# A change to a kernel

A Trainium2 kernel in raw Bass. Each change is traced through the code before it is run; then its result is given, and at the end why.

## The inputs

From the reference program:

~~~python
kernel_name = 'mk_seq_postln_d1_jaxref_r4_69a562'
_drawn_inputs = setup_inputs
def setup_inputs(seed: int=0):
    np.random.seed(seed)
    _w = jnp.asarray
    def _L0_attn_setup():
        import jax, jax.numpy as jnp
        import numpy as np
        B, L, D = (2, 512, 256)
        H, HD = (16, 64)
        LD = 64
        key = jax.random.key(seed)
        ks = jax.random.split(key, 6)
        s = lambda fan_in: 1.0 / np.sqrt(fan_in)
        x_bld = jax.random.normal(ks[0], (B, L, D), dtype=jnp.float32)
        Wq = jax.random.normal(ks[1], (D, H, HD), dtype=jnp.float32) * s(D)
        Wkv_down = jax.random.normal(ks[2], (D, LD), dtype=jnp.float32) * s(D)
        Wk_up = jax.random.normal(ks[3], (LD, H, HD), dtype=jnp.float32) * s(LD)
        Wv_up = jax.random.normal(ks[4], (LD, H, HD), dtype=jnp.float32) * s(LD)
        Wout = jax.random.normal(ks[5], (H, HD, D), dtype=jnp.float32) * s(H * HD)
        return {'x_bld': x_bld, 'Wq': Wq, 'Wkv_down': Wkv_down, 'Wk_up': Wk_up, 'Wv_up': Wv_up, 'Wout': Wout}
    _L0_attn_in = _L0_attn_setup()
    def _L0_ffn_setup():
        import math
        import jax, jax.numpy as jnp
        import numpy as np
        CAPACITY_FACTOR = 1.25
        key = jax.random.key(seed)
        ks = jax.random.split(key, 5)
        B, S, H, F, E = (4, 1024, 256, 256, 32)
        scale_in = 1.0 / math.sqrt(H)
        scale_mid = 1.0 / math.sqrt(F)
        return {'x': jax.random.normal(ks[0], (B, S, H), dtype=jnp.float32), 'w_router': jax.random.normal(ks[1], (H, E), dtype=jnp.float32) * scale_in, 'w_gate': jax.random.normal(ks[2], (E, H, F), dtype=jnp.float32) * scale_in, 'w_up': jax.random.normal(ks[3], (E, H, F), dtype=jnp.float32) * scale_in, 'w_down': jax.random.normal(ks[4], (E, F, H), dtype=jnp.float32) * scale_mid}
    _L0_ffn_in = _L0_ffn_setup()
    _d = {'L0_attn_x_bld': _L0_attn_in['x_bld'], 'L0_attn_Wq': _L0_attn_in['Wq'], 'L0_attn_Wkv_down': _L0_attn_in['Wkv_down'], 'L0_attn_Wk_up': _L0_attn_in['Wk_up'], 'L0_attn_Wv_up': _L0_attn_in['Wv_up'], 'L0_attn_Wout': _L0_attn_in['Wout'], 'L0_ffn_w_router': _L0_ffn_in['w_router'], 'L0_ffn_w_gate': _L0_ffn_in['w_gate'], 'L0_ffn_w_up': _L0_ffn_in['w_up'], 'L0_ffn_w_down': _L0_ffn_in['w_down']}
    _x0 = _d['L0_attn_x_bld']
    _d['L0_attn_x_bld'] = jax.random.normal(jax.random.fold_in(jax.random.key(seed), 1), (8, 1024, 256), dtype=_x0.dtype)
    del _x0
    return _d
def setup_inputs(seed=0):
    import zlib
    import numpy as np
    out = dict(_drawn_inputs(seed))
    spreads = {}
    factors = {}
    for name, (base, spread) in spreads.items():
        noise = np.random.default_rng([zlib.crc32(name.encode()), seed]).standard_normal(out[name].shape)
        drawn = base * np.exp(spread * noise) if base else spread * noise
        out[name] = jnp.asarray(drawn.astype(out[name].dtype))
    for name, factor in factors.items():
        out[name] = (out[name] * factor).astype(out[name].dtype)
    return out
~~~

## The kernel

This version passes the check below. Parts that the changes do not touch are left out, as marked.

~~~python
import math
from contextlib import ExitStack
import numpy as np
import concourse.bass as bass
from concourse import mybir
ALU = mybir.AluOpType
ACT = mybir.ActivationFunctionType
AX = mybir.AxisListType
F32 = mybir.dt.float32
F32R = mybir.dt.float32r
BF16 = mybir.dt.bfloat16
I32 = mybir.dt.int32
P = 128
BANK = 512
EPS = 1e-5
MASKED = -1e30
FAR = 2.0 ** 22
def build_layer(nc, x, Wq, Wkv, Wk_up, Wv_up, Wout, w_router, w_gate, w_up, w_down, out):
    B, L, D = x.shape
    _, H, HD = Wq.shape
    LD = Wkv.shape[1]
    E, _, F = w_gate.shape
    T = B * L
    C = int(math.ceil(1.25 * T / E))
    NT = L // P
    NPAIR = H // 2
    KD = D // P
    KF = F // P
    HPB = BANK // P
    assert HD == 64 and LD == 64 and KD == 2 and KF == 2 and NT == 8 and D == 256 and C <= BANK
    SLOTS = E * C
    W = D + 2
    GATE, TOKEN = D, D + 1
    BLOCKS = [(r, min(P, C - r)) for r in range(0, C, P)]
    NB = len(BLOCKS)
    AHEAD = 8
    assert E % AHEAD == 0
    PAIRS = B * NPAIR
    NSLOT = 12
    SLOT = [(0, j) for j in range(HPB)] + [(1, j) for j in range(NT)]
    first_query = lambda t: P * max(0, SLOT[t][1] - HPB * SLOT[t][0])
    on_diagonal = lambda t: SLOT[t][1] >= HPB * SLOT[t][0]
# ... lines 43 to 50 stand in the diff
    NADD = 11
    ADDS_OF = [2, 2, 3, 4, 5, 5, 6, 7, 8, 9, 10, 11]
    slots_x = nc.dram_tensor("slots_x", [SLOTS, W], F32, kind="Internal").ap()
    x_tiles = x.rearrange("b (t p) d -> b p t d", p=P)
    out_tiles = out.rearrange("b (t p) d -> b p t d", p=P)
    out_rows = out.rearrange("b l d -> (b l) d")
    with ExitStack() as ctx:
        def sb(name, shape, dt=F32, stack=ctx):
            return stack.enter_context(nc.sbuf_tensor(name, shape, dt))
        def sem(name):
            return ctx.enter_context(nc.semaphore(name))
        turned_ps = [ctx.enter_context(nc.psum_tensor(f"turned_ps{i}", [P, 2, BANK], F32)) for i in range(2)]
        row_ps = [ctx.enter_context(nc.psum_tensor(f"row_ps{i}", [P, BANK], F32)) for i in range(2)]
        value_ps = ctx.enter_context(nc.psum_tensor("value_ps", [P, BANK], F32))
        misc_ps = ctx.enter_context(nc.psum_tensor("misc_ps", [P, BANK], F32))
        ident = sb("ident", [P, P])
# ... lines 67 to 71 left out
        attn = ExitStack()
# ... lines 73 to 79 left out
        x_in = [sb(f"x_in{i}", [P, NT, D], F32, attn) for i in range(2)]
# ... lines 81 to 85 left out
        fold_hi = sb("fold_hi", [P, KD, NPAIR * P], F32R, attn)
        fold_lo = sb("fold_lo", [P, KD, NPAIR * P], F32R, attn)
        fold_v = sb("fold_v", [P, NPAIR, D], F32, attn)
# ... lines 89 to 91 left out
        sums = [sb(f"sums{c}", [P, 2, BANK], F32, attn) for c in range(2)]
# ... lines 93 to 95 left out
        sums_cols = sb("sums_cols", [P, BANK], F32, attn)
# ... lines 97 to 99 left out
        x1 = sb("x1", [P, NT, W], F32, attn)
        x1T = sb("x1T", [P, KD, L], F32, attn)
# ... lines 102 to 105 left out
        wkv2 = sb("wkv2", [P, KD, 2 * LD], F32, attn)
        wkv_hi = sb("wkv_hi", [P, KD, 2 * LD], F32R, attn)
        wkv_lo = sb("wkv_lo", [P, KD, 2 * LD], F32R, attn)
        wr = sb("wr", [P, KD, E], F32, attn)
        logit = sb("logit", [P, NT, E], F32, attn)
# ... lines 111 to 118 left out
        at = [0]
        def carve(cols):
            at[0] += cols
            return room[:, at[0] - cols:at[0]]
        wq_in = carve(KD * H * HD).rearrange("p (k n) -> p k n", k=KD)
        wqT = carve(NPAIR * D)
        wk_in = carve(H * HD)
        wv_in = carve(H * HD)
# ... lines 127 to 138 stand in the diff
        ex_y = sb("ex_y", [P, 4, NB, D], F32, tail)
        neg_mean = sb("neg_mean", [P, 4 * NB], F32, tail)
# ... lines 141 to 147 stand in the diff
        misc_full = sem("misc_full")
        misc_free = sem("misc_free")
        x_loaded = [sem(f"x_loaded{i}") for i in range(2)]
        wkv_split = sem("wkv_split")
        fold_hi_done = sem("fold_hi_done")
# ... lines 153 to 157 left out
        max_done = sem("max_done")
# ... lines 159 to 183 left out
        ex_loaded = [sem(f"ex_loaded{i}") for i in range(AHEAD)]
# ... lines 185 to 188 left out
        ex_h_ready = [sem(f"ex_h_ready{f}") for f in range(KF)]
        ex_y_full = sem("ex_y_full")
        ex_y_free = [sem(f"ex_y_free{i}") for i in range(2)]
# ... lines 192 to 209 stand in the diff
            if gp:
                late[3].append(("sums", gp - 1, 1))
# ... lines 212 to 236 left out
        for gp in range(PAIRS):
# ... lines 238 to 242 left out
        def wait_full(eng, use):
            if use in FIRST:
                eng.wait_ge(first_full, FIRST[use] + 1)
                return first_bank(FIRST[use])
            eng.wait_ge(misc_full, MISC[use] + 1)
            return misc_ps[:, :]
        def free_of(use):
            return first_free[FIRST[use] % 4] if use in FIRST else misc_free
        def wait_emptied(eng, use):
            if use in FIRST:
                eng.wait_ge(first_free[FIRST[use] % 4], FIRST[use] // 4 + 1)
            else:
                eng.wait_ge(misc_free, MISC[use] + 1)
# ... lines 256 to 258 left out
        NCONST = 17
# ... lines 260 to 278 stand in the diff
                for h in range(2):
                    sp.dma_start(q_max[0:LD, c, h, :].bitcast(F32), q_hl[gp % 2][h * LD:(h + 1) * LD, h, cols].bitcast(F32)
                                 ).then_inc(q_max_loaded[c], 16)
                wait_emptied(sp, ("maxT", gp, c))
# ... lines 283 to 285 left out
            for gp in range(PAIRS):
                b, p = divmod(gp, NPAIR)
                if gp:
                    sp.wait_ge(turned_full, NSLOT * gp)
                load_q_max(gp, 1)
# ... lines 291 to 296 stand in the diff
                if b and p == 3 and b + 1 < B:
                    sp.wait_ge(alone_stored, 16 * b)
                    sp.dma_start(x_in[(b + 1) % 2][:, :, :], x_tiles[b + 1]).then_inc(x_loaded[(b + 1) % 2], 16)
            sp.wait_ge(alone_ready, B)
            sp.dma_start(out_tiles[LAST], x_in[LAST % 2][:, :, :]).then_inc(alone_stored, 16)
            sp.wait_ge(sent, 16 * NT * B)
            sp.wait_ge(routed, B)
            sp.wait_ge(misc_free, len(MISC))
            sp.wait_ge(gate_exp, B)
            sp.wait_ge(alone_stored, 16 * B)
# ... lines 307 to 313 stand in the diff
                if e >= AHEAD:
                    sp.wait_ge(ex_sent[e % 4], 16 * NB * ((e - AHEAD) // 4 + 1))
# ... lines 316 to 319 left out
        def _(pool):
# ... lines 321 to 335 left out
            nc.gpsimd.affine_select(out=future[:, BANK - P:], in_=future[:, BANK - P:], pattern=[[-1, P]],
                                    compare_op=ALU.is_ge, fill=MASKED, base=0, channel_multiplier=1
                                    ).then_inc(const_ready, 1)
            nc.gpsimd.affine_select(out=before_bf[:, :], in_=before_bf[:, :], pattern=[[1, P]], compare_op=ALU.is_gt,
# ... lines 340 to 351 stand in the diff
                block = probs[:, n % NPROBS, :, q0:q0 + P]
# ... lines 353 to 382 left out
            def roots(b, hf):
# ... lines 384 to 397 left out
                nc.gpsimd.tensor_tensor(alone[:, 2, tiles], alone[:, 1, tiles], minus_half[:, tiles], ALU.pow
# ... lines 399 to 404 stand in the diff
            for gp in range(PAIRS):
                b, p = divmod(gp, NPAIR)
# ... lines 407 to 449 left out
        def _(pe):
            def take(use):
                if use in FIRST:
                    n = FIRST[use]
                    if n >= 4:
                        pe.wait_ge(first_free[n % 4], n // 4)
                    return first_bank(n)
                if MISC[use]:
                    pe.wait_ge(misc_free, MISC[use])
                return misc_ps[:, :]
# ... lines 460 to 498 stand in the diff
                    mm = nc.tensor.matmul(bank, w[:, kd, :], x[:, kd, hf * BANK:(hf + 1) * BANK],
                                          start=(n == 0), stop=(n == len(passes) - 1))
                return mm
            def turn_x(b, c):
                use = ("xT", b, c)
                bank = take(use)
                kd, t0 = c // 2, HPB * (c % 2)
# ... lines 506 to 523 left out
            def project_q(gp, hf):
                use = ("q", gp, hf)
                b, p = divmod(gp, NPAIR)
                if p == 0:
                    wait_emptied(pe, ("xT", b, hf))
                    wait_emptied(pe, ("xT", b, 2 + hf))
                bank = take(use)
                w = slice(p * P, (p + 1) * P)
# ... lines 532 to 538 stand in the diff
                    if gp % NPAIR == 0:
                        wait_emptied(pe, ("lat", b, u // (2 * HPB)))
                if n >= 2:
                    pe.wait_ge(max_done, n - 1)
                k0, k1 = k * BANK, min((i + 1) * P, (k + 1) * BANK)
                dst = row_ps[n % 2]
                nc.tensor.matmul(dst[:, 0:k1 - k0], q_hl[gp % 2][:, h, i * P:(i + 1) * P], lat_hi[b % 2][:, k0:k1],
                                 start=True, stop=True).then_inc(rows_full, 1)
            def turn_max(gp, c):
# ... lines 548 to 554 stand in the diff
            def turned_scores(gp, t):
                n = gp * NSLOT + t
# ... lines 557 to 570 left out
            def values(n0):
                for n in (n0, n0 + 1):
# ... lines 573 to 585 left out
                    for h in range(2):
                        mm = nc.tensor.matmul(value_ps[h * LD:(h + 1) * LD, q0:BANK], lat_keys[b % 2][:, j, :],
                                              probs[:, n % NPROBS, h, q0:BANK], start=(j == 0),
# ... lines 589 to 599 stand in the diff
                    pe.wait_ge(normalised, 2 * (NPAIR * (b + 1) - 1) + i // HPB + 1)
                for j in range(NPAIR):
                    mm = nc.tensor.matmul(bank[:, 0:D], headsT[:, (NPAIR * b + j) % NHEADS, i * P:(i + 1) * P], fold_v[:, j, :],
# ... lines 603 to 622 stand in the diff
                for d in range(1, NT):
# ... lines 624 to 630 stand in the diff
                turn_x(0, c)
# ... lines 632 to 643 stand in the diff
                for t in range(NSLOT):
# ... lines 645 to 653 stand in the diff
                        STAGES[use[0]](*use[1:])
            values(PAIRS * NSLOT - 2)
# ... lines 656 to 672 left out
            def gate_and_up(e):
                pe.wait_ge(ex_t_ready, e + 1)
                for f in range(KF):
                    if e:
                        pe.wait_ge(ex_h_ready[f], e)
# ... lines 678 to 684 stand in the diff
                for f in range(KF):
                    pe.wait_ge(ex_h_ready[f], e + 1)
                for n, (r0, nr) in enumerate(BLOCKS):
                    bank, uses = y_use(e, n)
                    if uses:
# ... lines 690 to 696 stand in the diff
            for e in range(0, E, 2):
# ... lines 698 to 701 left out
                for u in range(2):
# ... lines 703 to 725 stand in the diff
            def high_latents(b, hf):
                cols = slice(hf * BANK, (hf + 1) * BANK)
                bank = wait_full(act, ("lat", b, hf))
                nc.scalar.copy(lat_hi[b % 2][:, cols], bank).then_inc(lat_hi_done, 1)
# ... lines 730 to 765 left out
            for c in (0, 2, 1, 3):
# ... lines 767 to 775 stand in the diff
                    exponentials(gp, t)
# ... lines 777 to 815 left out
        def _(dve):
# ... lines 817 to 820 left out
            def settle():
# ... lines 822 to 840 stand in the diff
                bank = wait_full(dve, use)
                cols = slice((c % 2) * BANK, (c % 2 + 1) * BANK)
# ... lines 843 to 856 left out
            def low_q(gp, hf):
# ... lines 858 to 862 left out
                nc.vector.tensor_tensor(q[LD:, 0, cols], bank[0:LD, :], q[0:LD, 0, cols].bitcast(F32), ALU.subtract)
                nc.vector.tensor_tensor(q[0:LD, 1, cols], bank[LD:, :], q[LD:, 1, cols].bitcast(F32), ALU.subtract
# ... lines 865 to 871 stand in the diff
                if u in (0, 2 * HPB) and gp:
                    dve.wait_ge(misc_full, MISC["maxT", gp - 1, c] + 1)
                dst = neg_max[0][:, at:at + 1] if c == 0 else unit_max[:, at, k:k + 1]
                dve.wait_ge(rows_full, n + 1)
                if k * BANK + width == (i + 1) * P:
                    nc.vector.tensor_tensor_reduce(masked_row[n % 2][:, 0:width], row_ps[n % 2][:, 0:width], future[:, BANK - width:],
                                                   scale=-1.0, scalar=-MASKED, op0=ALU.add, op1=ALU.min, accum_out=dst
                                                   ).then_inc(max_done, 1)
                else:
                    nc.vector.tensor_reduce(dst, row_ps[n % 2][:, 0:width], AX.X, ALU.max, negate=True
                                            ).then_inc(max_done, 1)
                if u == NU - 1:
                    dve.wait_ge(max_done, n + 1)
                    nc.vector.tensor_reduce(neg_max[1][:, :], unit_max[:, :, :], AX.X, ALU.min).then_inc(max_combined, 1)
            def copy_max(gp, c):
# ... lines 887 to 890 left out
                nc.vector.tensor_copy(max_rows[c][:, :], bank[0:NT, 0:P]).then_inc(misc_free, 1)
            def invert(gp, c):
# ... lines 893 to 899 stand in the diff
                dve.wait_ge(inverse_done, n + 1)
# ... lines 901 to 907 left out
            def add_x(b, i):
                use = ("proj", b, i)
                if b and i == 0:
# ... lines 911 to 917 stand in the diff
                    statistics(b, i)
# ... lines 919 to 932 left out
            over = lambda k: rt[:, k, :].unsqueeze(2).to_broadcast([P, NT, E])
            each = expert_m[:, :].unsqueeze(1).to_broadcast([P, NT, E])
# ... lines 935 to 941 stand in the diff
                nc.vector.tensor_tensor(work_a[:, :, :], logit[:, :, :], over(0), ALU.subtract).then_inc(logit_ready, 1)
                step(nc.vector.tensor_tensor(logit[:, :, :], logit[:, :, :], over(0), ALU.is_equal))
# ... lines 944 to 949 left out
            def place(b):
# ... lines 951 to 954 left out
                step(nc.vector.reciprocal(rt[:, 2, :], rt[:, 1, :]))
# ... lines 956 to 962 stand in the diff
                step(nc.vector.tensor_tensor(earlier[:, :, :], earlier[:, :, :],
# ... lines 964 to 977 left out
            for c in (0, 2, 1, 3):
# ... lines 979 to 988 stand in the diff
                b, p = divmod(gp, NPAIR)
# ... lines 990 to 998 stand in the diff
                    if b and (p, t) in ((0, 8), (1, 0)):
# ... lines 1000 to 1053 left out
_OUT = "layer_out"
def kernel(**inputs):
# ... lines 1056 to 1059 left out
    for name in _INS:
        a = np.ascontiguousarray(inputs[name])
        arrays["in_" + name] = a
        aps.append(nc.dram_tensor("in_" + name, a.shape, mybir.dt.from_np(a.dtype), kind="ExternalInput").ap())
    aps.append(nc.dram_tensor(_OUT, inputs["L0_attn_x_bld"].shape, F32, kind="ExternalOutput").ap())
# ... lines 1065 to 1067 left out
~~~

## The check

Each version is built for the chip and then run in the instruction-level simulator with its race detector on. The run must end, and the outputs must be finite and agree with the reference within bounds. A version can fail by a data race, a semaphore race, a deadlock, NaN or inf, wrong values, a read of memory that it has not written, or a refusal by the build. The simulator fills memory that was never written with NaN and refuses most reads of bytes that still belong to an earlier tile. The race detector takes semaphore waits and drains, with what follows from them, as order. Queue order serves between TensorE's matmuls and transposes, except in the row-tile case below; on another engine it does not order a compute instruction's write after an earlier compute instruction's read, whatever the distance. It also counts as data races, when nothing orders them, two engines on one PSUM bank and 32-partition quadrant, reads included; two matmuls from different row tiles of one tiling mode into one bank and quadrant; and two Pool instructions in which different Q7 cores both read or both write the same 16 partitions, the cores being counted from each operand's start partition. A wait on an engine's compute instruction covers its earlier compute instructions. Most reads of SBUF or PSUM bytes last written under another tensor's name are refused, padding included.

## Change 1, to the kernel above

~~~diff
--- before.py
+++ after.py
@@ -43,8 +43,12 @@
     UNITS = ([(h, i, 0) for i in range(HPB) for h in range(2)]
              + [(h, i, k) for i in range(HPB, NT) for k in range(2) for h in range(2)])
     NU = len(UNITS)
-    UNITS_AT = [range(2 * t, 2 * t + 2) for t in range(NSLOT)]
-    assert NU == 2 * NSLOT
+    UNITS_AT = {(gp, t): [(gp + 1, u) for u in range(2 * t, 2 * t + 2)] for gp in range(PAIRS - 1) for t in range(NSLOT)}
+    for t in range(HPB):
+        UNITS_AT[0, t] = [(0, u) for u in range(2 * HPB + 4 * t, 2 * HPB + 4 * t + 4)] + UNITS_AT[0, t]
+    UNIT_ORDER = [(0, u) for u in range(2 * HPB)] + [unit for at in sorted(UNITS_AT) for unit in UNITS_AT[at]]
+    UNIT = {unit: n for n, unit in enumerate(UNIT_ORDER)}
+    assert len(UNIT) == PAIRS * NU == len(UNIT_ORDER)
     kept_by = lambda n: n // NSLOT * NT + sum(on_diagonal(t) for t in range(n % NSLOT + 1))
     NPROBS = 6
     NHEADS = NPAIR + 1
@@ -127,12 +131,11 @@
         wkT = carve(NPAIR * LD)
         wvT = carve(NPAIR * LD)
         wout_in = x1[:, :, 0:D]
-        ZR = 2
-        zero_rows = carve(ZR * W).rearrange("p (r w) -> p r w", r=ZR)
+        zero_rows = sb("zero_rows", [P, 1, W], F32, attn)
         attn.close()
         tail = ExitStack()
         ex_x = sb("ex_x", [P, AHEAD, NB, W], F32, tail)
-        ex_w = sb("ex_w", [P, AHEAD, 3, 2, D], F32, tail)
+        ex_w = [sb(f"ex_w{k}", [P, 3, 2, D], F32, tail) for k in range(AHEAD)]
         ex_xT = sb("ex_xT", [P, 4, KD, C], F32, tail)
         ex_s = sb("ex_s", [P, 4, KF, C], F32, tail)
         ex_h = sb("ex_h", [P, 4, KF, C], F32, tail)
@@ -141,7 +144,9 @@
         shift = sb("shift", [P, 4 * NB], F32, tail)
         tail.close()
         const_ready = sem("const_ready")
-        w_loaded = sem("w_loaded")
+        wkv_loaded = sem("wkv_loaded")
+        wq_loaded = sem("wq_loaded")
+        wv_loaded = sem("wv_loaded")
         zeroed = sem("zeroed")
         first_full = sem("first_full")
         first_free = [sem(f"first_free{i}") for i in range(4)]
@@ -192,18 +197,18 @@
         shift_ready = sem("shift_ready")
         ex_o_ready = sem("ex_o_ready")
         ex_sent = [sem(f"ex_sent{i}") for i in range(4)]
-        FIRST_USES = ([("wqT", c) for c in range(4)] + [("wkT", 0), ("wvT", 0)]
-                      + [("A", h, kd) for h in range(2) for kd in range(KD)]
-                      + [("V", h, c) for h in range(2) for c in range(4)]
-                      + [("xT", 0, c) for c in (0, 2, 1, 3)] + [("lat", 0, hf) for hf in range(2)]
-                      + [("q", 0, 0), ("q", 0, 1), ("q", 1, 0), ("keys", 0)])
+        FIRST_USES = ([("xT", 0, c) for c in (0, 2, 1, 3)] + [("lat", 0, hf) for hf in range(2)]
+                      + [("wqT", c) for c in range(4)] + [("wkT", 0)]
+                      + [("A", h, kd) for kd in range(KD) for h in range(2)]
+                      + [("q", 0, 0), ("q", 0, 1), ("q", 1, 0), ("keys", 0), ("wvT", 0)]
+                      + [("V", h, c) for c in range(4) for h in range(2)])
         FIRST = {u: i for i, u in enumerate(FIRST_USES)}
         first_bank = lambda n: turned_ps[n // 2 % 2][:, n % 2, :]
         EARLY, LATE = {}, {}
         for gp in range(PAIRS):
             b, p = divmod(gp, NPAIR)
             late = {t: [] for t in range(NSLOT)}
-            late[0].append(("maxT", gp, 1))
+            late[0 if gp else HPB - 1].append(("maxT", gp, 1))
             if gp + 1 < PAIRS:
                 late[1].append(("q", gp + 1, 1))
                 EARLY[gp, 4] = [("maxT", gp + 1, 0)]
@@ -260,19 +265,16 @@
         block = ctx.enter_context(nc.Block())
         @block.sync
         def _(sp):
-            sp.dma_start(wq_in, Wq.rearrange("(k p) h e -> p k (h e)", p=P)).then_inc(w_loaded, 16)
-            sp.dma_start(wk_in[0:LD, :], Wk_up.rearrange("c h e -> c (h e)")).then_inc(w_loaded, 16)
-            sp.dma_start(wv_in[0:LD, :], Wv_up.rearrange("c h e -> c (h e)")).then_inc(w_loaded, 16)
-            sp.dma_start(wout_in, Wout.rearrange("(j h) e o -> (h e) j o", h=2)).then_inc(w_loaded, 16)
-            sp.dma_start(wkv2[:, :, 0:LD], Wkv.rearrange("(k p) c -> p k c", p=P)).then_inc(w_loaded, 16)
-            sp.dma_start(wkv2[:, :, LD:], Wkv.rearrange("(k p) c -> p k c", p=P)).then_inc(w_loaded, 16)
-            sp.dma_start(wr[:, :, :], w_router.rearrange("(k p) e -> p k e", p=P)).then_inc(w_loaded, 16)
-            for b in range(2):
-                sp.dma_start(x_in[b][:, :, :], x_tiles[b]).then_inc(x_loaded[b], 16)
-            sp.wait_ge(const_ready, 2)
-            zero_view = slots_x.rearrange("(n r p) w -> n p r w", r=ZR, p=P)
-            for n in range(zero_view.shape[0]):
-                sp.dma_start(zero_view[n], zero_rows).then_inc(zeroed, 16)
+            sp.dma_start(wkv2[:, :, 0:LD], Wkv.rearrange("(k p) c -> p k c", p=P)).then_inc(wkv_loaded, 16)
+            sp.dma_start(wkv2[:, :, LD:], Wkv.rearrange("(k p) c -> p k c", p=P)).then_inc(wkv_loaded, 16)
+            sp.dma_start(x_in[0][:, :, :], x_tiles[0]).then_inc(x_loaded[0], 16)
+            sp.dma_start(wq_in, Wq.rearrange("(k p) h e -> p k (h e)", p=P)).then_inc(wq_loaded, 16)
+            sp.dma_start(wk_in[0:LD, :], Wk_up.rearrange("c h e -> c (h e)")).then_inc(wq_loaded, 16)
+            sp.dma_start(wv_in[0:LD, :], Wv_up.rearrange("c h e -> c (h e)")).then_inc(wv_loaded, 16)
+            sp.dma_start(wout_in, Wout.rearrange("(j h) e o -> (h e) j o", h=2)).then_inc(wv_loaded, 16)
+            sp.dma_start(wr[:, :, :], w_router.rearrange("(k p) e -> p k e", p=P)).then_inc(wv_loaded, 16)
+            sp.dma_start(x_in[1][:, :, :], x_tiles[1]).then_inc(x_loaded[1], 16)
+            zero_view = slots_x.rearrange("(n r p) w -> n p r w", n=NPAIR, p=P)
             def load_q_max(gp, c):
                 cols = slice(c * BANK, (c + 1) * BANK)
                 sp.wait_ge(q_hi_done, 2 * gp + c + 1)
@@ -291,6 +293,10 @@
                 if gp + 1 < PAIRS:
                     sp.wait_ge(turned_full, NSLOT * gp + HPB)
                     load_q_max(gp + 1, 0)
+                if b == 0:
+                    sp.wait_ge(const_ready, 2)
+                    sp.dma_start(zero_view[p], zero_rows[:, :, :].to_broadcast([P, SLOTS // P // NPAIR, W])
+                                 ).then_inc(zeroed, 16)
                 if b and p == 2:
                     sp.wait_ge(alone_ready, b)
                     sp.dma_start(out_tiles[b - 1], x_in[(b - 1) % 2][:, :, :]).then_inc(alone_stored, 16)
@@ -307,7 +313,7 @@
             def load_expert(e):
                 k = e % AHEAD
                 for m, w in enumerate((w_gate, w_up, w_down)):
-                    sp.dma_start(ex_w[:, k, m], w[e].rearrange("(k p) f -> p k f", p=P)).then_inc(ex_loaded[k], 16)
+                    sp.dma_start(ex_w[k][:, m], w[e].rearrange("(k p) f -> p k f", p=P)).then_inc(ex_loaded[k], 16)
                 for n, (r0, nr) in enumerate(BLOCKS):
                     sp.dma_start(ex_x[0:nr, k, n, :], slots_x[e * C + r0:e * C + r0 + nr, :]).then_inc(ex_loaded[k], 16)
             for e in range(E):
@@ -340,12 +346,11 @@
                                     fill=0.0, base=0, channel_multiplier=-1).then_inc(const_ready, 1)
             nc.gpsimd.tensor_copy(expert_m[:, :], expert_i[:, :]).then_inc(const_ready, 1)
             nc.gpsimd.tensor_copy(token_f[:, :], token_i[:, :]).then_inc(const_ready, 1)
-            pool.wait_ge(w_loaded, 16 * 7)
+            pool.wait_ge(wkv_loaded, 32)
             nc.gpsimd.tensor_copy(wkv_hi[:, :, :], wkv2[:, :, :]).then_inc(wkv_split, 1)
             pool.wait_ge(wkv_split, 1)
             nc.gpsimd.tensor_tensor(wkv_lo[:, :, :], wkv2[:, :, :], wkv_hi[:, :, :].bitcast(F32), ALU.subtract
                                     ).then_inc(wkv_split, 1)
-            pool.wait_ge(zeroed, 16 * (SLOTS // (ZR * P)))
             def keep_past(gp, t):
                 n = gp * NSLOT + t
                 q0 = first_query(t)
@@ -399,6 +404,8 @@
                                         ).then_inc(alone_scale, 1)
             def send(b, i):
                 pool.wait_ge(send_ready, b + 1)
+                if b == 0:
+                    pool.wait_ge(zeroed, 16 * NPAIR)
                 nc.gpsimd.indirect_dma_start(
                     out=slots_x, out_offset=bass.IndirectOffsetOnAxis(ap=send_idx[:, i:i + 1], axis=0),
                     in_=x1[:, i, :], in_offset=None, bounds_check=SLOTS - 1, oob_is_err=False).then_inc(sent, 16)
@@ -460,39 +467,6 @@
             def full_of(use):
                 return first_full if use in FIRST else misc_full
             pe.wait_ge(const_ready, NCONST)
-            pe.wait_ge(w_loaded, 16 * 7)
-            for c in range(4):
-                bank = take(("wqT", c))
-                for k in range(4):
-                    j, kd = 2 * c + k // 2, k % 2
-                    mm = nc.tensor.transpose(bank[:, k * P:(k + 1) * P], wq_in[:, kd, j * P:(j + 1) * P], ident[:, :])
-                mm.then_inc(first_full, 1)
-            for name, w in (("wkT", wk_in), ("wvT", wv_in)):
-                bank = take((name, 0))
-                for j in range(NPAIR):
-                    mm = nc.tensor.transpose(bank[:, j * LD:(j + 1) * LD], w[0:LD, j * P:(j + 1) * P], ident[0:LD, 0:LD])
-                mm.then_inc(first_full, 1)
-            for c in range(4):
-                wait_emptied(pe, ("wqT", c))
-            wait_emptied(pe, ("wkT", 0))
-            wait_emptied(pe, ("wvT", 0))
-            for h in range(2):
-                rows = slice(h * HD, (h + 1) * HD)
-                for kd in range(KD):
-                    bank = take(("A", h, kd))
-                    for j in range(NPAIR):
-                        mm = nc.tensor.matmul(bank[:, j * LD:(j + 1) * LD],
-                                              wqT[rows, j * D + kd * P:j * D + (kd + 1) * P],
-                                              wkT[rows, j * LD:(j + 1) * LD], start=True, stop=True)
-                    mm.then_inc(first_full, 1)
-            for h in range(2):
-                rows = slice(h * HD, (h + 1) * HD)
-                for c in range(4):
-                    bank = take(("V", h, c))
-                    for j in (2 * c, 2 * c + 1):
-                        mm = nc.tensor.matmul(bank[rows, (j % 2) * D:(j % 2 + 1) * D], wvT[rows, j * LD:(j + 1) * LD],
-                                              wout_in[rows, j, :], start=True, stop=True)
-                    mm.then_inc(first_full, 1)
             def product(bank, w_hi, w_lo, hf):
                 passes = [(w, x, kd) for w, x in ((w_hi, xT_hi), (w_lo, xT_hi), (w_hi, xT_lo)) for kd in range(KD)]
                 for n, (w, x, kd) in enumerate(passes):
@@ -532,7 +506,7 @@
                 product(bank, fold_hi[:, :, w], fold_lo[:, :, w], hf).then_inc(full_of(use), 1)
             def row_scores(gp, u):
                 h, i, k = UNITS[u]
-                n = gp * NU + u
+                n = UNIT[gp, u]
                 b = gp // NPAIR
                 if u in (0, 2 * HPB):
                     wait_emptied(pe, ("q", gp, u // (2 * HPB)))
@@ -548,7 +522,7 @@
                 use = ("maxT", gp, c)
                 bank = take(use)
                 if c == 0:
-                    pe.wait_ge(max_done, gp * NU + 2 * HPB)
+                    pe.wait_ge(max_done, UNIT[gp, 2 * HPB - 1] + 1)
                 else:
                     pe.wait_ge(max_combined, gp + 1)
                 nc.tensor.transpose(bank[0:NT, 0:P], neg_max[c][:, :], ident[:, :]).then_inc(misc_full, 1)
@@ -589,11 +563,12 @@
                                               stop=(j == HPB * (c + 1) - 1))
                 mm.then_inc(values_done, 1)
             def total(gp, c):
-                bank = take(("sums", gp, c))
+                use = ("sums", gp, c)
+                bank = take(use)
                 pe.wait_ge(added, gp * NADD + (HPB if c == 0 else NADD))
                 for h in range(2):
                     mm = nc.tensor.matmul(bank[h * LD:(h + 1) * LD, :], ones_f[:, :], sums[c][:, h, :], start=True, stop=True)
-                mm.then_inc(misc_full, 1)
+                mm.then_inc(full_of(use), 1)
             def project_out(b, i):
                 bank = take(("proj", b, i))
                 if i % HPB == 0:
@@ -603,20 +578,23 @@
                                           start=(j == 0), stop=(j == NPAIR - 1))
                 mm.then_inc(misc_full, 1)
             def turn_x1(b, hf, kd):
-                bank = take(("x1T", b, hf, kd))
+                use = ("x1T", b, hf, kd)
+                bank = take(use)
                 pe.wait_ge(x1_ready, b * 2 + hf + 1)
                 for k in range(HPB):
                     mm = nc.tensor.transpose(bank[:, k * P:(k + 1) * P], x1[:, hf * HPB + k, kd * P:(kd + 1) * P], ident[:, :])
-                mm.then_inc(misc_full, 1)
+                mm.then_inc(full_of(use), 1)
             def route(b):
-                bank = take(("logits", b))
+                use = ("logits", b)
+                bank = take(use)
                 for i in range(NT):
                     for kd in range(KD):
                         mm = nc.tensor.matmul(bank[:, i * E:(i + 1) * E], x1T[:, kd, i * P:(i + 1) * P],
                                               wr[:, kd, :], start=(kd == 0), stop=(kd == KD - 1))
-                mm.then_inc(misc_full, 1)
+                mm.then_inc(full_of(use), 1)
             def count(b):
-                bank = take(("pos", b))
+                use = ("pos", b)
+                bank = take(use)
                 pe.wait_ge(onehot_ready, b + 1)
                 nc.tensor.matmul(bank[:, 0:NT * E], before_bf[:, :], onehot[:, :, :].rearrange("p t e -> p (t e)"),
                                  start=True, stop=False)
@@ -624,7 +602,7 @@
                     nc.tensor.matmul(bank[:, d * E:NT * E], ones_bf[:, :],
                                      onehot[:, 0:NT - d, :].rearrange("p t e -> p (t e)"), start=False, stop=False)
                 nc.tensor.matmul(bank[:, 0:NT * E], ones_bf[:, :], earlier[:, :, :].rearrange("p t e -> p (t e)"),
-                                 start=False, stop=True).then_inc(misc_full, 1)
+                                 start=False, stop=True).then_inc(full_of(use), 1)
             STAGES = {"xT": turn_x, "lat": make_latents, "keys": turn_latents, "q": project_q, "maxT": turn_max,
                       "sums": total, "proj": project_out, "x1T": turn_x1, "logits": route, "pos": count}
             for c in (0, 2, 1, 3):
@@ -632,12 +610,54 @@
             pe.wait_ge(wkv_split, 2)
             for hf in range(2):
                 make_latents(0, hf)
+            pe.wait_ge(wq_loaded, 32)
+            for c in range(4):
+                bank = take(("wqT", c))
+                for k in range(4):
+                    j, kd = 2 * c + k // 2, k % 2
+                    mm = nc.tensor.transpose(bank[:, k * P:(k + 1) * P], wq_in[:, kd, j * P:(j + 1) * P], ident[:, :])
+                mm.then_inc(first_full, 1)
+            bank = take(("wkT", 0))
+            for j in range(NPAIR):
+                mm = nc.tensor.transpose(bank[:, j * LD:(j + 1) * LD], wk_in[0:LD, j * P:(j + 1) * P], ident[0:LD, 0:LD])
+            mm.then_inc(first_full, 1)
+            for c in range(4):
+                wait_emptied(pe, ("wqT", c))
+            wait_emptied(pe, ("wkT", 0))
+            for kd in range(KD):
+                banks = [take(("A", h, kd)) for h in range(2)]
+                for j in range(NPAIR):
+                    for h in range(2):
+                        rows = slice(h * HD, (h + 1) * HD)
+                        mm = nc.tensor.matmul(banks[h][:, j * LD:(j + 1) * LD],
+                                              wqT[rows, j * D + kd * P:j * D + (kd + 1) * P],
+                                              wkT[rows, j * LD:(j + 1) * LD], start=True, stop=True)
+                        if j == NPAIR - 1:
+                            mm.then_inc(first_full, 1)
+            for h in range(2):
+                for kd in range(KD):
+                    wait_emptied(pe, ("A", h, kd))
             for gp, hf in ((0, 0), (0, 1), (1, 0)):
                 project_q(gp, hf)
             turn_latents(0)
-            for u in range(NU):
+            for u in range(2 * HPB):
                 row_scores(0, u)
             turn_max(0, 0)
+            pe.wait_ge(wv_loaded, 48)
+            bank = take(("wvT", 0))
+            for j in range(NPAIR):
+                mm = nc.tensor.transpose(bank[:, j * LD:(j + 1) * LD], wv_in[0:LD, j * P:(j + 1) * P], ident[0:LD, 0:LD])
+            mm.then_inc(first_full, 1)
+            wait_emptied(pe, ("wvT", 0))
+            for c in range(4):
+                banks = [take(("V", h, c)) for h in range(2)]
+                for j in (2 * c, 2 * c + 1):
+                    for h in range(2):
+                        rows = slice(h * HD, (h + 1) * HD)
+                        mm = nc.tensor.matmul(banks[h][rows, (j % 2) * D:(j % 2 + 1) * D], wvT[rows, j * LD:(j + 1) * LD],
+                                              wout_in[rows, j, :], start=True, stop=True)
+                        if j % 2:
+                            mm.then_inc(first_full, 1)
             for use in FIRST_USES[-4:]:
                 wait_emptied(pe, use)
             for gp in range(PAIRS):
@@ -645,9 +665,8 @@
                     turned_scores(gp, t)
                     for use in EARLY.get((gp, t), []):
                         STAGES[use[0]](*use[1:])
-                    if gp + 1 < PAIRS:
-                        for u in UNITS_AT[t]:
-                            row_scores(gp + 1, u)
+                    for unit in UNITS_AT.get((gp, t), []):
+                        row_scores(*unit)
                     if t % 2 == 0 and gp + t:
                         values(gp * NSLOT + t - 2)
                     for use in LATE[gp, t]:
@@ -678,7 +697,7 @@
                     for m in range(2):
                         for kd in range(KD):
                             mm = nc.tensor.matmul(turned_ps[f][:, m, 0:C],
-                                                  ex_w[:, e % AHEAD, m, kd, f * P:(f + 1) * P], ex_xT[:, e % 4, kd, :],
+                                                  ex_w[e % AHEAD][:, m, kd, f * P:(f + 1) * P], ex_xT[:, e % 4, kd, :],
                                                   start=(kd == 0), stop=(kd == KD - 1))
                     mm.then_inc(ex_g_full, 1)
             def down(e):
@@ -690,7 +709,7 @@
                         pe.wait_ge(ex_y_free[bank], uses)
                     for f in range(KF):
                         mm = nc.tensor.matmul(ex_ring[2 + bank][0:nr, 0:D], ex_h[:, e % 4, f, r0:r0 + nr],
-                                              ex_w[:, e % AHEAD, 2, f, :], start=(f == 0), stop=(f == KF - 1))
+                                              ex_w[e % AHEAD][:, 2, f, :], start=(f == 0), stop=(f == KF - 1))
                     mm.then_inc(ex_y_full, 1)
             for u in range(2):
                 transpose_rows(u)
@@ -703,23 +722,6 @@
                     down(e + u)
         @block.scalar
         def _(act):
-            for name, dst in (("wkT", wkT), ("wvT", wvT)):
-                use = (name, 0)
-                bank = wait_full(act, use)
-                nc.scalar.copy(dst, bank).then_inc(free_of(use), 1)
-            for h in range(2):
-                for kd in range(KD):
-                    bank = wait_full(act, ("A", h, kd))
-                    dst = fold_hi[:, kd, :].rearrange("p (j h c) -> p j h c", h=2, c=LD)[:, :, h, :]
-                    nc.scalar.activation(dst, bank.rearrange("p (j c) -> p j c", c=LD), ACT.Copy, scale=float(HD) ** -0.5
-                                         ).then_inc(fold_hi_done, 1)
-            for h in range(2):
-                rows = slice(h * HD, (h + 1) * HD)
-                for c in range(4):
-                    use = ("V", h, c)
-                    bank = wait_full(act, use)
-                    nc.scalar.copy(fold_v[rows, 2 * c:2 * c + 2, :].rearrange("p j n -> p (j n)"), bank[rows, :]
-                                   ).then_inc(free_of(use), 1)
             def high_x(b, c):
                 bank = wait_full(act, ("xT", b, c))
                 nc.scalar.copy(xT_hi[:, c // 2, (c % 2) * BANK:(c % 2 + 1) * BANK], bank).then_inc(xT_hi_done, 1)
@@ -767,9 +769,27 @@
                 high_x(0, c)
             for hf in range(2):
                 high_latents(0, hf)
+            use = ("wkT", 0)
+            bank = wait_full(act, use)
+            nc.scalar.copy(wkT, bank).then_inc(free_of(use), 1)
+            for kd in range(KD):
+                for h in range(2):
+                    bank = wait_full(act, ("A", h, kd))
+                    dst = fold_hi[:, kd, :].rearrange("p (j h c) -> p j h c", h=2, c=LD)[:, :, h, :]
+                    nc.scalar.activation(dst, bank.rearrange("p (j c) -> p j c", c=LD), ACT.Copy, scale=float(HD) ** -0.5
+                                         ).then_inc(fold_hi_done, 1)
             for gp, hf in ((0, 0), (0, 1), (1, 0)):
                 high_q(gp, hf)
-            act.wait_ge(zeroed, 16 * (SLOTS // (ZR * P)))
+            use = ("wvT", 0)
+            bank = wait_full(act, use)
+            nc.scalar.copy(wvT, bank).then_inc(free_of(use), 1)
+            for c in range(4):
+                for h in range(2):
+                    rows = slice(h * HD, (h + 1) * HD)
+                    use = ("V", h, c)
+                    bank = wait_full(act, use)
+                    nc.scalar.copy(fold_v[rows, 2 * c:2 * c + 2, :].rearrange("p j n -> p (j n)"), bank[rows, :]
+                                   ).then_inc(free_of(use), 1)
             for gp in range(PAIRS):
                 b, p = divmod(gp, NPAIR)
                 for t in range(NSLOT):
@@ -822,19 +842,6 @@
                 dve.wait_ge(dve_step, steps[0])
             for i in range(2):
                 nc.vector.memset(lat_lo[i][LD:LD + 1, :].bitcast(F32), 1.0)
-            for c in range(4):
-                use = ("wqT", c)
-                bank = wait_full(dve, use)
-                nc.vector.tensor_copy(wqT[:, c * BANK:(c + 1) * BANK], bank).then_inc(free_of(use), 1)
-            for h in range(2):
-                for kd in range(KD):
-                    use = ("A", h, kd)
-                    part = lambda w: w[:, kd, :].rearrange("p (j h c) -> p j h c", h=2, c=LD)[:, :, h, :]
-                    dve.wait_ge(fold_hi_done, h * KD + kd + 1)
-                    bank = wait_full(dve, use)
-                    nc.vector.scalar_tensor_tensor(part(fold_lo), bank.rearrange("p (j c) -> p j c", c=LD),
-                                                   float(HD) ** -0.5, part(fold_hi).bitcast(F32),
-                                                   ALU.mult, ALU.subtract).then_inc(free_of(use), 1)
             def low_x(b, c):
                 use = ("xT", b, c)
                 dve.wait_ge(xT_hi_done, 4 * b + (0, 2, 1, 3).index(c) + 1)
@@ -865,7 +872,7 @@
                                         ).then_inc(free_of(use), 1)
             def row_max(gp, u):
                 h, i, k = UNITS[u]
-                n = gp * NU + u
+                n = UNIT[gp, u]
                 c = i // HPB
                 width = min((i + 1) * P, (k + 1) * BANK) - k * BANK
                 at = h * HPB + i % HPB
@@ -893,7 +900,7 @@
                 use = ("sums", gp, c)
                 n = 2 * gp + c
                 bank = wait_full(dve, use)
-                nc.vector.transpose(sums_cols[:, :], bank).then_inc(misc_free, 1)
+                nc.vector.transpose(sums_cols[:, :], bank).then_inc(free_of(use), 1)
                 wait_emptied(dve, use)
                 nc.vector.reciprocal(rinv[:, :], sums_cols[:, :].rearrange("p (n q) -> p n q", q=32)[:, :, 0]
                                      ).then_inc(inverse_done, 1)
@@ -911,7 +918,7 @@
                     dve.wait_ge(sent, 16 * NT * b)
                 dve.wait_ge(x_loaded[b % 2], 16 * (b // 2 + 1))
                 bank = wait_full(dve, use)
-                nc.vector.tensor_tensor(x1[:, i, 0:D], bank[:, 0:D], x_in[b % 2][:, i, :], ALU.add).then_inc(misc_free, 1)
+                nc.vector.tensor_tensor(x1[:, i, 0:D], bank[:, 0:D], x_in[b % 2][:, i, :], ALU.add).then_inc(free_of(use), 1)
                 if i % HPB:
                     statistics(b, i - 1)
                 if i % HPB == HPB - 1:
@@ -935,7 +942,7 @@
             def choose(b):
                 use = ("logits", b)
                 bank = wait_full(dve, use)
-                nc.vector.tensor_copy(logit[:, :, :].rearrange("p t e -> p (t e)"), bank[:, 0:NT * E]).then_inc(misc_free, 1)
+                nc.vector.tensor_copy(logit[:, :, :].rearrange("p t e -> p (t e)"), bank[:, 0:NT * E]).then_inc(free_of(use), 1)
                 wait_emptied(dve, use)
                 step(nc.vector.tensor_reduce(rt[:, 0, :], logit[:, :, :], AX.X, ALU.max))
                 settle()
@@ -956,7 +963,7 @@
                 bank = wait_full(dve, use)
                 nc.vector.tensor_tensor(work_a[:, :, :], onehot[:, :, :],
                                         bank[:, 0:NT * E].rearrange("p (t e) -> p t e", e=E), ALU.mult
-                                        ).then_inc(misc_free, 1)
+                                        ).then_inc(free_of(use), 1)
                 wait_emptied(dve, use)
                 step(nc.vector.tensor_reduce(in_tiles[:, :], onehot[:, :, :].rearrange("p t e -> p e t"), AX.X, ALU.add))
                 settle()
@@ -979,10 +986,23 @@
                 low_x(0, c)
             for hf in range(2):
                 low_latents(0, hf)
+            for c in range(4):
+                use = ("wqT", c)
+                bank = wait_full(dve, use)
+                nc.vector.tensor_copy(wqT[:, c * BANK:(c + 1) * BANK], bank).then_inc(free_of(use), 1)
+            for kd in range(KD):
+                for h in range(2):
+                    use = ("A", h, kd)
+                    part = lambda w: w[:, kd, :].rearrange("p (j h c) -> p j h c", h=2, c=LD)[:, :, h, :]
+                    dve.wait_ge(fold_hi_done, KD * kd + h + 1)
+                    bank = wait_full(dve, use)
+                    nc.vector.scalar_tensor_tensor(part(fold_lo), bank.rearrange("p (j c) -> p j c", c=LD),
+                                                   float(HD) ** -0.5, part(fold_hi).bitcast(F32),
+                                                   ALU.mult, ALU.subtract).then_inc(free_of(use), 1)
             for gp, hf in ((0, 0), (0, 1), (1, 0)):
                 low_q(gp, hf)
             copy_keys(0)
-            for u in range(NU):
+            for u in range(2 * HPB):
                 row_max(0, u)
             copy_max(0, 0)
             for gp in range(PAIRS):
@@ -990,9 +1010,8 @@
                 for t in range(NSLOT):
                     for use in EARLY.get((gp, t), []):
                         STAGES[use[0]](*use[1:])
-                    if gp + 1 < PAIRS:
-                        for u in UNITS_AT[t]:
-                            row_max(gp + 1, u)
+                    for unit in UNITS_AT.get((gp, t), []):
+                        row_max(*unit)
                     for use in LATE[gp, t]:
                         if use[0] in STAGES:
                             STAGES[use[0]](*use[1:])
~~~

### Trace

1. Hunks in order.
- `UNITS_AT` becomes a dict that moves units 8..23 of pair 0 into slots (0,0..3); `UNIT` numbers the units.
- `zero_rows` leaves `room` for its own [P,1,W] tensor; `ex_w` splits into eight tensors.
- `w_loaded` splits into `wkv_loaded`, `wq_loaded`, `wv_loaded`.
- `FIRST_USES` is reordered; ("maxT",0,1) moves to slot 3.
- SP loads are reordered; the zero fill becomes 8 broadcast DMAs inside batch 0.
- The pool waits for `zeroed` in `send`; ACT's wait on it goes.
- PE, ACT and DVE setup blocks move after the latents, the A and V matmuls interleave h, and some increments go through `full_of`/`free_of`.

2. Unit numbering. NU = 8 + 16 = 24. `UNIT_ORDER` has 8 + 16 + 63*24 = 1536 = 64*24 entries, so the assert holds. Slot (0,0) holds (0,8..11),(1,0),(1,1) as n = 8..13. Slot (0,3) holds (0,20..23) as 26..29 and (1,6),(1,7) as 30,31. From gp = 2, n = 24*gp + u as before. PE and DVE walk the same lists between EARLY and LATE, so `rows_full >= n+1` and `max_done >= n-1` pair on the same `row_ps[n % 2]`.

3. Can interleaving two pairs damage the maxima? Units (1,0..7) write `neg_max[0]` after `misc_full >= MISC["maxT",0,0]+1`, and `turn_max(0,0)` is issued before the loop. Units (0,8..23) write `unit_max`. The combine at n = 29 waits `max_done >= 30`. The next write to `unit_max` is (1,8) at slot (0,4), behind the full count of maxT(0,1), itself behind `max_combined >= 1`. That also orders the write after the DVE read. `turn_max(1,0)` waits for UNIT[1,7]+1 = 32, reached in slot (0,3). `masked_row[n%2]` is reused only once `rows_full` implies unit n-2 has ended. The data stays apart.

4. Does slot 3 for maxT(0,1) deadlock? PE issues units 26..31 and then the transpose; DVE does the units and the combine before `copy_max(0,1)`. PE needs half 1 of `q_max` only at t = 4, since `SLOT[4] = (1,0)`. SP's `load_q_max(0,1)` waits for that emptied bank, which DVE frees in slot 3. ("q",1,1) now takes the misc bank before it, in slot 1. The left-out lines build `MISC`; the printed ones put both uses in the `late` lists. Unit (1,8) needs q(1,1), emptied in slot 1. No cycle appears.

5. FIRST ring. New indices: xT 0..3, lat 4,5, wqT 6..9, wkT 10, A 11..14, q 15,16,17, keys 18, wvT 19, V 20..27. PE's takes follow that order exactly. A(0,0)=11 takes bank 3 after `first_free[3] >= 2` (uses 3, 7); A(1,0)=12 takes bank 0 after `>= 3` (0, 4, 8). V(1,1)=23 takes bank 3 after `>= 5` (3, 7, 11, 15, 19). `FIRST_USES[-4:]` is now uses 24..27, one per bank, each waited at 7. Question: does that drop the old wait on keys? Use 18 is the fifth use of bank 2, so `first_free[2] >= 7` covers it.

6. Row tiles. Interleaved h = 0 and h = 1 matmuls read rows 0:64 and 64:128, so a shared bank and quadrant would conflict. A pairs use banks 3/0 and 1/2; V pairs use 0/1 and 2/3. V's h = 0 always has 0 or 2, h = 1 always 1 or 3. A(1,1)=14 follows the 64-row wkT transposes in bank 2, behind `first_free[2] >= 3`, which is wkT's copy. The full-height q matmuls follow `wait_emptied` on every A. Every change of tile within a bank has a semaphore between.

7. Increments in the pairs. For A each `mm.then_inc` fires at j = 7, h = 0 then 1, matching 11,12; for V at odd j, matching 20,21. The Trainium skill's TensorE page says matmuls complete in program order, so counts name the right bank. ACT's `fold_hi_done` order is kd outer, h inner; DVE waits `KD*kd+h+1` = 1,2,3,4, the same order. DVE frees an A bank after ACT has read it.

8. Engine order for deadlock. ACT: x, latents, wkT, A, q, wvT, V. DVE: x, latents, wqT, A, q, keys, eight maxima, `copy_max`. PE: x, latents, wqT, wkT, A, q, keys, eight units, maxT, wvT, V. Each consumer follows PE's order.

9. Loads. `wkv_loaded` gets 2*16 = 32 and the pool waits 32. `wq_loaded` gets 32, waited before wq_in and wk_in are read. `wv_loaded` gets 48 (wv, wout, wr), waited before the wvT transposes, so `wout_in` and the later `wr` reads are covered. All are full counts, as the Trainium skill's DMA page requires where DMAs share a semaphore.

10. Zero fill. SLOTS = 32*320 = 10240; n = 8, p = 128 give r = 10, and `SLOTS // P // NPAIR` = 10, matching the broadcast source. The DMA page permits a repeating source. Eight DMAs give 128 = `16 * NPAIR`, and the pool waits for that before the first send. SP issues the last in gp = 7, needing only work of pairs 7 and 8; batch 0's sends need its last projections. The line writing `zero_rows` is left out, and `const_ready >= 2` is unchanged. The tensor is one row of 1032 bytes per partition in `attn`; the total cannot be formed.

11. Overlays. Removing ACT's wait on `zeroed` matters only if DMA still read `room`; it no longer does. `room`'s tensor is left out, but wvT is the last thing read there, and turned scores come after V on PE, so exponentials and anything behind them are ordered. Tail tensors are written after SP's `sent` wait, behind the pool's `zeroed` wait.

12. q buffers. `high_q(2,1)` overwrites half 1 of `q_hl[0]`, now read by units up to slot (0,3). It waits for a bank PE fills in slot (1,1), after those reads.

13. `full_of` and `free_of` return the misc semaphores for misc uses, and each changed function defines `use`. Each `ex_w[k]` is loaded under its own name behind `ex_loaded[k]`.

14. Forecast: no fault is established. The riskiest new access is the interleaved A/V writes into `turned_ps`, closed by `banks = [take(...) for h in range(2)]` giving distinct banks; next is the late zero fill, closed by `pool.wait_ge(zeroed, 16 * NPAIR)`. What remains is in left-out lines.

Verdict before the run: it passes the check (chance of passing: 86 in 100).

### Result

The version passed the check. It also gave the right result on a Trainium2 chip.

## Why change 1 passed

A near version deadlocked:

~~~text
DeadlockException: Deadlock detected!
simulate(): machine quiescent with 60 timeline(s) still parked — deadlock:
  core 0 I-1130: parked on SemWait { wait: SyncWait { sync_type: semaphore, id: 126, ant_name: Some("exp_done"), wait_mode: sem_ge_imm, wait_value: Some(2), wait_reg: None }, receive_overhead_ns: 35 }
  core 0 I-20151: parked on SemWait { wait: SyncWait { sync_type: semaphore, id: 125, ant_name: Some("turned_full"), wait_mode: sem_ge_imm, wait_value: Some(2), wait_reg: None }, receive_overhead_ns: 8 }
[cut]
~~~

From that version to this one (the hunks that bear on the fault; 11 others are left out):

~~~diff
--- before.py
+++ after.py
@@ -209,5 +209,5 @@
             b, p = divmod(gp, NPAIR)
             late = {t: [] for t in range(NSLOT)}
-            late[0].append(("maxT", gp, 1))
+            late[0 if gp else HPB - 1].append(("maxT", gp, 1))
             if gp + 1 < PAIRS:
                 late[1].append(("q", gp + 1, 1))
~~~

The easiest place to break was the second-half maximum of pair 0. The change moves units (0,8) to (0,23) into slots (0,0) to (0,3), four to a slot. `turn_max(0, 1)` issues `pe.wait_ge(max_combined, gp + 1)`. DVE makes that increment only after unit (0,23), n = 29, whose scores PE computes in slot (0,3). `late[0 if gp else HPB - 1]` puts the transpose in slot 3, after those scores; `copy_max(0, 1)` follows in the same slot on DVE.

The near version kept `late[0].append(("maxT", gp, 1))`. PE then waited in slot (0,0) for scores that PE itself would issue up to three slots later. The printed lines give this cycle. The message fits it: `turned_full` never reached 2, since slot (0,1)'s scores lay behind the parked PE, and `exp_done` never reached 2 either. That these two parked waits are downstream of PE's wait is likely; the cut message does not print `max_combined`.

In the original kernel slot 0 was safe because `for u in range(NU): row_scores(0, u)` ran before the loop. For later pairs, all units of pair gp are issued during pair gp - 1, so slot 0 remains right. The deciding rule comes from the code: an in-order stream must not wait for a result that depends on its own later instruction.

The trace in hindsight. Step 4 decided it: it asked whether slot 3 for ("maxT",0,1) deadlocks, and found units n = 26..31 issued before the transpose on PE, and units, combine and `copy_max` in that order on DVE. Steps 2 and 3 supplied the numbering it needs. Step 14 ranked the A/V bank writes and the zero fill as riskiest and left out the transpose's place, which the near run shows to be fatal when wrong. Step 4 rested on the left-out construction of `MISC`, step 10 on the unseen write of `zero_rows`, step 11 on the unseen tensor behind `room`. The pass settles these doubts for the checker, and the chip run gave the right result.

To carry over. When work that ran before a loop is spread over its slots, find every wait in the loop that needs the last piece, and check that its slot comes no earlier than that piece on the same engine. Test the first trip separately where only that trip's work was moved.
